# A change to a kernel

A Trainium2 kernel in Tile. Each change is traced through the code before it is run; then its result is given, and at the end why.

## The inputs

From the reference program:

~~~python
kernel_name = 'mk_conv_preact_d4_conv_nchw192_60f436'
~~~

The reference program's inputs, by name, type and shape:

~~~text
x: float32 [8, 192, 56, 56]
L0_conv_filt_w: float32 [192, 200]
L1_conv_ln_gamma: float32 [192]
L1_conv_ln_beta: float32 [192]
L1_conv_in_proj_W: float32 [1024, 64]
L1_conv_conv_W: float32 [512, 4]
L1_conv_conv_b: float32 [512]
L1_conv_x_proj_W: float32 [36, 512]
L1_conv_dt_proj_W: float32 [512, 4]
L1_conv_dt_proj_b: float32 [512]
L1_conv_A_log: float32 [512, 16]
L1_conv_D: float32 [512]
L1_conv_out_proj_W: float32 [64, 512]
L1_conv_proj_W: float32 [192, 192]
L1_conv_proj_b: float32 [192]
L1_conv_skip_scale: float32 [1]
L2_conv_proj_w: float32 [192, 192]
L2_conv_proj_b: float32 [192]
L2_conv_in_proj_w: float32 [768, 192]
L2_conv_conv_w: float32 [384, 4]
L2_conv_conv_b: float32 [384]
L2_conv_xproj_w: float32 [44, 384]
L2_conv_dtproj_w: float32 [384, 12]
L2_conv_dtproj_b: float32 [384]
L2_conv_A_log: float32 [384, 16]
L2_conv_Dp: float32 [384]
L2_conv_out_w: float32 [192, 384]
L3_conv_W_in: float32 [192, 768]
L3_conv_conv_w: float32 [384, 4]
L3_conv_conv_b: float32 [384]
L3_conv_W_x: float32 [44, 384]
L3_conv_W_dt: float32 [384, 12]
L3_conv_b_dt: float32 [384]
L3_conv_A_log: float32 [384, 16]
L3_conv_D: float32 [384]
L3_conv_W_out: float32 [192, 384]
~~~

## The kernel

This version passes the check below. Parts that the changes do not touch are left out, as marked.

~~~python
import math
from contextlib import ExitStack
import numpy as np
import concourse.bass as bass
import concourse.tile as tile
from concourse import mybir
from concourse._compat import with_exitstack
F32 = mybir.dt.float32
BF16 = mybir.dt.bfloat16
AF = mybir.ActivationFunctionType
ALU = mybir.AluOpType
NB, CH, HH, WW = 8, 192, 56, 56
L = HH * WW
NS = 16
CP = 96
NCT = 2
RC = 8
T = RC * WW
NCH = L // T
KK = 5
PADW = WW + KK - 1
EXP_SET = "natural_log_exp_and_others"
IMAGES = range(NB)
NR = NQ = 4
PSUM = bass.MemoryType.PSUM
DRAM = bass.MemoryType.DRAM
class Layer:
    pass
class Step:
    def __init__(self, matmuls, rest, left, cost=None, block=False):
        self.matmuls, self.rest, self.left, self.block = matmuls, rest, left, block
        self.cost = cost if cost is not None else 1.0 if matmuls else 0.3
        self.closes = block
        self.settles = False
def pause(cost=1.0):
    return Step(None, lambda: None, 9, cost)
def settle(cost=2.0):
    step = Step(None, lambda: None, 0, cost)
    step.settles = True
    return step
def flushed(cost=1.0):
    return Step(None, lambda: None, 0, cost)
class Steps:
    def __init__(self):
        self.pending = []
    def flush(self, left=0):
        while len(self.pending) > left:
            self.pending.pop(0)()
    def run(self, steps):
        for step in steps:
            self.flush(step.left)
            if step.matmuls is None:
                step.rest()
            else:
                step.matmuls()
                self.pending.append(step.rest)
@with_exitstack
def conv_mamba_stack(ctx: ExitStack, tc: tile.TileContext, a, out):
    nc = tc.nc
    cst = ctx.enter_context(tc.tile_pool(name="cst", bufs=1))
    xpool = ctx.enter_context(tc.tile_pool(name="xpool", bufs=1))
    dram = ctx.enter_context(tc.tile_pool(name="dram", bufs=1, space=DRAM))
    banks = Layer()
    n_const = [0]
    def const(shape, src=None, eng=None, dt=F32):
        n_const[0] += 1
        t = cst.tile(shape, dt, tag=f"k{n_const[0]}", name=f"k{n_const[0]}")
        if src is not None:
            (eng or nc.sync).dma_start(out=t, in_=src)
        return t
    def mm_tile():
        return banks.mm.tile([128, 512], F32, tag="mm", name="mm")
    def scan_banks(stack):
        banks.mm = stack.enter_context(tc.tile_pool(name="ps_m", bufs=2, space=PSUM))
        banks.y = stack.enter_context(tc.tile_pool(name="ps_y", bufs=1, space=PSUM))
        banks.b = stack.enter_context(tc.tile_pool(name="ps_b", bufs=1, space=PSUM))
        da = stack.enter_context(tc.tile_pool(name="ps_da", bufs=1, space=PSUM))
        banks.da = []
        for i in range(2):
            t = da.tile([128, 1024], F32, tag=f"da{i}", name=f"da{i}")
            nc.vector.memset(t[:, 63:64], 0.0)
            nc.vector.memset(t[:, 512:513], 0.0)
            banks.da.append(t)
    ident = const([128, 128], a["ident"])
    gavg = const([CP, CP], a["gavg"])
    lavg = const([CP, CP], a["lavg"])
    filt = const([CP, NCT, 2, 128])
    nc.vector.memset(filt, 0.0)
    by_tap = a["L0_filt"].rearrange("(t p) f -> p t f", p=CP)
    for k in range(KK):
        nc.sync.dma_start(out=filt[:, :, k // 4, 32 * (k % 4) : 32 * (k % 4) + 32], in_=by_tap[:, :, 40 * k : 40 * k + 32])
        for c0 in (32, 64) if k == 4 else (32 + 32 * (k // 2),):
            c1 = c0 + 16 if k == 4 else c0 + 8 * (k % 2)
            nc.sync.dma_start(out=filt[:, :, 1, c1 : c1 + 8], in_=by_tap[:, :, 40 * k + 32 : 40 * k + 40])
    eps = const([128, 1])
    nc.vector.memset(eps, 1e-5)
    zeros = const([128, 128])
    nc.vector.memset(zeros, 0.0)
    fold = const([128, 32])
    nc.vector.tensor_reduce(fold, ident.rearrange("p (e n) -> p e n", n=4), mybir.AxisListType.X, ALU.add)
    def per_channel(name, p):
        return a[name].rearrange("(t p) -> p t", p=p)
    pick_b = const([96, NQ, 128], dt=BF16)
    nc.vector.memset(pick_b, 0.0)
    for i in range(3):
        nc.vector.tensor_copy(
            pick_b[32 * i : 32 * i + NS].rearrange("k q (e n) -> k q e n", n=4),
            ident[:NS, :NS].rearrange("k (n q) -> k q n", q=NQ).unsqueeze(2).to_broadcast([NS, NQ, 32, 4]),
        )
    minus = const([96, 2, NS], dt=BF16)
    nc.vector.memset(minus, 0.0)
    for m in range(2):
        for i in range(m + 1):
            nc.vector.tensor_scalar_mul(minus[32 * i : 32 * i + NS, m, :], ident[:NS, :NS], -1.0)
    parts = [const([96, T], dt=BF16) for _ in range(2)]
    for t in parts:
        nc.vector.memset(t, 0.0)
    def ssm_weights(pre, nd, rank, twice):
        w = Layer()
        w.pre, w.nd, w.rank = pre, nd, rank
        w.convb = const([128, nd], per_channel(pre + "conv_b", 128), nc.scalar)
        w.dtb = const([128, nd], per_channel(pre + "dt_b", 128), nc.scalar)
        if twice:
            nc.vector.tensor_add(w.dtb, w.dtb, w.dtb)
        w.convw = const([128, nd, 4], a[pre + "conv_w"].rearrange("(j p) k -> p j k", p=128))
        w.dvec = const([128, nd], per_channel(pre + "D", 128))
        w.neg_a = const([128, nd * NR, NQ])
        nc.sync.dma_start(out=w.neg_a, in_=a[pre + "A_log"].rearrange("(g e) (n q) -> (e n) g q", e=32, q=NQ))
        nc.scalar.activation(w.neg_a, w.neg_a, AF.Exp)
        nc.vector.tensor_scalar_mul(w.neg_a, w.neg_a, -1.0)
        return w
    nc.scalar.preload_act_table_set(EXP_SET)
    w1 = ssm_weights("L1_", 4, 4, False)
    w2 = ssm_weights("L2_", 3, 12, False)
    w3 = ssm_weights("L3_", 3, 12, True)
    w1.projb = const([CP, NCT], per_channel("L1_proj_b", CP))
    w2.projb = const([CP, NCT], per_channel("L2_proj_b", CP))
    g96 = const([CP, NCT], per_channel("L1_gamma", CP))
    b96 = const([CP, NCT], per_channel("L1_beta", CP))
    g64 = const([64, 3], per_channel("L1_gamma", 64))
    b64 = const([64, 3], per_channel("L1_beta", 64))
    skip = const([64, 1], a["L1_skip"].partition_broadcast(64))
    skip_d = const([64, 64])
    nc.vector.tensor_scalar_mul(skip_d, ident[:64, :64], skip[:, 0:1])
    w1.inconv = const([128, 2, 512])
    with tc.tile_pool(name="setup", bufs=1) as pool:
        inw = pool.tile([128, 512], F32, tag="inw", name="inw")
        taps = pool.tile([128, 512, 4], F32, tag="taps", name="taps")
        for h in range(2):
            nc.sync.dma_start(out=inw[64 * h : 64 * h + 64], in_=a["L1_in_proj"][:, :512])
        nc.scalar.dma_start(out=taps, in_=a["L1_conv_w"].partition_broadcast(128))
        for h in range(2):
            s = slice(64 * h, 64 * h + 64)
            for k in range(2):
                nc.vector.tensor_mul(w1.inconv[s, k, :], inw[s, :], taps[s, :, 3 - 2 * k - h])
    w1.inz = const([64, 512], a["L1_in_proj"][:, 512:])
    def merge_embedding(pool, w):
        w.inb = pool.tile([128, 2 * w.nd], F32, tag="w_inb", name="w_inb")
        with ExitStack() as stack:
            tmp = stack.enter_context(tc.tile_pool(name="merge", bufs=1))
            proj = tmp.tile([CP, NCT, CH], F32, tag="proj", name="proj")
            nc.sync.dma_start(out=proj, in_=a["L2_proj"].rearrange("(t p) o -> p t o", p=CP))
            turned = tmp.tile([CP, NCT, CH], F32, tag="turned", name="turned")
            for t in range(NCT):
                pm = mm_tile()
                for k in range(NCT):
                    nc.tensor.matmul(
                        pm[:CP, k * CP : (k + 1) * CP], lhsT=proj[:, k, t * CP : (t + 1) * CP], rhs=ident[:CP, :CP],
                        start=True, stop=True,
                    )
                nc.vector.tensor_copy(turned[:, t, :], pm[:CP, :CH])
            for m in range(2 * w.nd):
                pm = mm_tile()
                for t in range(NCT):
                    nc.tensor.matmul(
                        pm[:, :1], lhsT=w.inw[:, t, m * 128 : (m + 1) * 128], rhs=w.projb[:, t : t + 1],
                        start=(t == 0), stop=(t == NCT - 1),
                    )
                nc.vector.tensor_copy(w.inb[:, m : m + 1], pm[:, :1])
            for h in range(2):
                s = slice(h * 384, (h + 1) * 384)
                pms = [mm_tile() for k in range(NCT)]
                for k in range(NCT):
                    for t in range(NCT):
                        nc.tensor.matmul(
                            pms[k][:CP, :384], lhsT=turned[:, t, k * CP : (k + 1) * CP], rhs=w.inw[:, t, s],
                            start=(t == 0), stop=(t == NCT - 1),
                        )
                for k in range(NCT):
                    nc.vector.tensor_copy(w.inw[:, k, s], pms[k][:CP, :384])
    def load_weights(pool, w):
        pre, nd = w.pre, w.nd
        def load(tag, shape, src, eng=nc.sync):
            t = pool.tile(shape, F32, tag=tag, name=tag)
            eng.dma_start(out=t, in_=src)
            return t
        w.xproj = pool.tile([128, nd, w.rank + 2 * NS], F32, tag="w_x", name="w_x")
        xproj = a[pre + "x_proj"].rearrange("(j p) m -> p j m", p=128)
        nc.sync.dma_start(out=w.xproj[:, :, : 2 * NS], in_=xproj[:, :, w.rank :])
        nc.sync.dma_start(out=w.xproj[:, :, 2 * NS :], in_=xproj[:, :, : w.rank])
        w.dtw = pool.tile([2 * NS + w.rank, nd * 128], F32, tag="w_dt", name="w_dt")
        nc.vector.memset(w.dtw[: 2 * NS], 0.0)
        nc.sync.dma_start(out=w.dtw[2 * NS :], in_=a[pre + "dt_proj"])
        if nd == 4:
            w.inb = None
            w.outw = load("w_out", [128, 4, 64], a[pre + "out_proj"].rearrange("(j p) m -> p j m", p=128))
            w.projw = load("w_proj", [64, 3, CH], a[pre + "proj"].rearrange("(i p) o -> p i o", p=64))
        else:
            w.inw = load("w_in", [CP, NCT, 768], a[pre + "in_proj"].rearrange("(t p) m -> p t m", p=CP))
            w.inb = None
            if pre == "L2_":
                merge_embedding(pool, w)
            w.outw = load("w_out", [128, 3, CH], a[pre + "out_proj"].rearrange("(j p) m -> p j m", p=128))
            w.convd = pool.tile([128, nd, 4, 128], F32, tag="w_conv", name="w_conv")
            for j in range(nd):
                for k in range(4):
                    nc.vector.tensor_scalar_mul(w.convd[:, j, k, :], ident, w.convw[:, j, k : k + 1])
        w.dd = pool.tile([128, nd, 128], F32, tag="w_d", name="w_d")
        for j in range(nd):
            nc.vector.tensor_scalar_mul(w.dd[:, j, :], ident, w.dvec[:, j : j + 1])
    norms = [[const([CP, 2, NCT]) for _ in IMAGES] for _ in range(4)]
    stream = [
        [[dram.tile([CP, NCT, T], F32, tag=f"x{layer}_{b}_{c}", name="stream") for c in range(NCH)] for b in IMAGES]
        for layer in range(3)
    ]
    def image(dram_ap, b, c):
        return dram_ap[b, :, c * T : (c + 1) * T].rearrange("(t p) s -> p t s", p=CP)
    def new_stats():
        return xpool.tile([CP, NCT, NCH, 6], F32, tag="stats", name="stats", bufs=3)
    def add_stats(stats, c, xc):
        for t in range(NCT):
            nc.vector.bn_stats(stats[:, t, c, :], xc[:, t, :])
    def group_norm_steps(stats, res):
        st = {}
        def mean():
            st["mv"] = mv = xpool.tile([CP, NCT, 2], F32, tag="gn_mv", name="gn_mv", bufs=2)
            for t in range(NCT):
                nc.vector.bn_aggr(mv[:, t, :], stats[:, t, :, :].rearrange("p c s -> p (c s)"))
            st["ps"] = mm_tile()
            nc.tensor.matmul(st["ps"][:CP, :NCT], lhsT=gavg, rhs=mv[:, :, 0], start=True, stop=True)
        def spread_of_means():
            mv = st["mv"]
            nc.vector.tensor_copy(res[:, 0, :], st["ps"][:CP, :NCT])
            st["d"] = d = xpool.tile([CP, NCT], F32, tag="gn_d", name="gn_d", bufs=2)
            nc.vector.tensor_sub(d, mv[:, :, 0], res[:, 0, :])
            nc.vector.tensor_mul(d, d, d)
            nc.vector.tensor_add(d, d, mv[:, :, 1])
        def var():
            st["ps"] = mm_tile()
            nc.tensor.matmul(st["ps"][:CP, :NCT], lhsT=gavg, rhs=st["d"], start=True, stop=True)
        def rstd():
            nc.scalar.activation(st["d"], st["ps"][:CP, :NCT], AF.Ln, bias=eps[:CP, :])
            nc.scalar.activation(res[:, 1, :], st["d"], AF.Exp, scale=-0.5)
            nc.vector.scalar_tensor_tensor(res[:, 0, :], res[:, 0, :], -1.0, res[:, 1, :], ALU.mult, ALU.mult)
        return [Step(mean, spread_of_means, 0), Step(var, rstd, 0)]
    def normalize(dst, src, gn, t):
        nc.scalar.activation(dst, src, AF.Identity, bias=gn[:, 0, t : t + 1], scale=gn[:, 1, t : t + 1])
    def involution(pool):
        heads = pool.tile([128, 32, 24], BF16, tag="heads", name="heads")
        four = pool.tile([128, 6, 4, 32], BF16, tag="four", name="four")
        for g in range(4):
            s = slice(32 * g, 32 * g + 32)
            nc.vector.tensor_copy(heads[s], ident[s, s].unsqueeze(2).to_broadcast([32, 32, 24]))
        for l in range(4):
            nc.vector.tensor_copy(
                four[:, :, l, :], heads[:, 8 * l : 8 * l + 8, :].rearrange("k h g -> k (h g)").rearrange("k (j e) -> k j e", e=32)
            )
        add_taps = pool.tile([128, 32], F32, tag="add_taps", name="add_taps")
        nc.vector.tensor_reduce(add_taps, ident.rearrange("p (l e) -> p e l", e=32), mybir.AxisListType.X, ALU.add)
        xpads = [pool.tile([CP, NCT, PADW, PADW], F32, tag=f"xpad{i}", name="xpad") for i in range(2)]
        for xpad in xpads:
# ... lines 272 to 286 left out
        def load(b, c):
            xt[b, c] = pool.tile([CP, NCT, T], F32, tag=f"x{c}", name=f"x{c}", bufs=1 if c < 2 else 2)
            nc.sync.dma_start(out=xt[b, c], in_=image(a["x"], b, c))
        def pad(b, c):
            for t in range(NCT):
                normalize(
                    xpads[b % 2][:, t, 2 + c * RC : 2 + (c + 1) * RC, 2 : WW + 2],
                    xt[b, c][:, t, :].rearrange("p (h w) -> p h w", w=WW), norms[0][b], t,
                )
        def shift(b, c):
            n = (RC + KK - 2) * PADW + WW
            shifted[b, c] = x4 = pool.tile([128, 6, (RC + KK - 1) * PADW], F32, tag="shifted", name="shifted", bufs=2)
            flat = xpads[b % 2].rearrange("p t h w -> p t (h w)")
            for l in range(4):
                for jj in range(3):
                    i0 = c * RC * PADW + l
                    nc.sync.dma_start(
                        out=x4[32 * l : 32 * l + 32, jj : jj + 4 : 3, :n], in_=flat[32 * jj : 32 * jj + 32, :, i0 : i0 + n]
                    )
        def filter_rows(b, c, m):
            r0 = c * RC
            if m == 0:
                filters[b, c] = pool.tile([128, 2, 3, T], BF16, tag="parts", name="parts", bufs=2)
            pf = mm_tile()
            for t in range(NCT):
                nc.tensor.matmul(
                    pf[:, :T], lhsT=filt[:, t, m, :], rhs=xpads[b % 2][:, t, r0 + 2 : r0 + 2 + RC, 2 : WW + 2],
                    start=(t == 0), stop=(t == NCT - 1),
                )
            left[m] = pool.tile([128, T], F32, tag="fsb", name="fsb", bufs=2)
            nc.scalar.copy(filters[b, c][:, m, 0, :], pf[:, :T])
            nc.scalar.copy(left[m], pf[:, :T])
        def split_filters(b, c, m):
            parts = filters[b, c]
            nc.gpsimd.tensor_sub(left[m], left[m], parts[:, m, 0, :])
            nc.scalar.copy(parts[:, m, 1, :], left[m])
            nc.gpsimd.tensor_sub(parts[:, m, 2, :], left[m], parts[:, m, 1, :])
        left = {}
        def spread_filters(b, c, items):
            rows = []
            for item in items:
                kind, k, i = item
                fb = fbs[item] = mm_tile()
                if kind == "four":
                    m, g, p, sel = k // 4, k % 4, 128, lambda s, i=i: four[s, i].rearrange("k l e -> k (l e)")
                else:
                    m, g, p = 1, 2 - (i if k == 4 else k < 2), CP
                    h = 16 + 4 * i if k == 4 else 8 * (k % 2) + 4 * i
                    sel = lambda s, h=h: heads[s, h : h + 4, :].rearrange("k h g -> k (h g)")
                rows.append((fb[:p, :T], sel(slice(32 * g, 32 * g + 32)), filters[b, c][32 * g : 32 * g + 32, m]))
            for p in range(3):
                for fb, sel, parts in rows:
                    nc.tensor.matmul(fb, lhsT=sel, rhs=parts[:, p, :], start=(p == 0), stop=(p == 2))
        def multiply(b, c, items):
            r0 = c * RC
            for item in items:
                kind, k, i = item
                if kind == "four":
                    prod = pool.tile([128, T], F32, tag="prod4" if k == 4 else "prod", name="prod", bufs=6 if k == 4 else 7)
                    x = shifted[b, c][:, i, :].rearrange("p (h w) -> p h w", w=PADW)[:, k : k + RC, :WW]
                else:
                    prod = pool.tile([CP, T], F32, tag="one", name="one", bufs=4)
# ... lines 349 to 359 left out
        def add_up():
# ... lines 361 to 366 left out
            if (b, c) not in sums:
                sums[b, c] = [banks.y.tile([128, 512], F32, tag=f"y{t}", name="y_inv") for t in range(NCT)], {}
            ys, count = sums[b, c]
            for e in group:
                j = e[2][2]
                count[j] = count.get(j, 0) + 1
                nc.tensor.matmul(
                    ys[j // 3][32 * (j % 3) : 32 * (j % 3) + 32, :T], lhsT=add_taps, rhs=e[3],
                    start=(count[j] == 1), stop=(count[j] == KK),
                )
                todo.remove(e)
        def finish(b, c):
            assert all(n == KK for n in sums[b, c][1].values())
            for t in range(NCT):
                y = pool.tile([CP, T], F32, tag="one", name="one", bufs=4)
                nc.scalar.copy(y, sums[b, c][0][t][:CP, :T])
                nc.gpsimd.tensor_add(xt[b, c][:, t, :], xt[b, c][:, t, :], y)
        def leave(b, c):
            if c == 0:
                stats_out[b] = new_stats()
            add_stats(stats_out[b], c, xt[b, c])
            nc.sync.dma_start(out=stream[0][b][c], in_=xt[b, c])
        def entry_stats(b, c):
            if c == 0:
                stats_in[b] = new_stats()
            add_stats(stats_in[b], c, xt[b, c])
# ... lines 393 to 448 left out
    def layer_norm_steps(pool, t, p, nk, gam, bet):
        st = {}
        def average(src):
            st["ps"] = mm_tile()
            for i in range(nk):
                nc.tensor.matmul(
                    st["ps"][:p, :T], lhsT=lavg[:p, :p], rhs=src()[:, i, :], start=(i == 0), stop=(i == nk - 1)
                )
        def center():
            v, pm = t(), st["ps"]
            nc.vector.tensor_sub(v, v, pm[:p, :T].unsqueeze(1).to_broadcast([p, nk, T]))
            st["sq"] = pool.tile([CP, 3, T], F32, tag="sq", name="sq")[:p, :nk, :]
            nc.scalar.activation(st["sq"], v, AF.Square)
        def rstd():
            pv = st["ps"]
            nc.scalar.activation(pv[:p, :T], pv[:p, :T], AF.Ln, bias=eps[:p, :])
            nc.scalar.activation(pv[:p, :T], pv[:p, :T], AF.Exp, scale=-0.5)
        def scale():
            v, pv = t(), st["ps"]
            nc.vector.tensor_mul(v, v, pv[:p, :T].unsqueeze(1).to_broadcast([p, nk, T]))
        def affine():
            v = t()
            for i in range(nk):
                nc.scalar.activation(v[:, i, :], v[:, i, :], AF.Identity, bias=bet[:, i : i + 1], scale=gam[:, i : i + 1])
        return [
            Step(lambda: average(t), center, 0, nk), flushed(), pause(1.5),
            Step(lambda: average(lambda: st["sq"]), rstd, 0, nk), flushed(), pause(),
            Step(None, scale, 0), pause(1.5), Step(None, affine, 0), pause(),
        ]
    def table_block(ops):
        ops()
        nc.scalar.preload_act_table_set(EXP_SET)
    def with_gates(ops, u):
        def all_ops():
            ops()
            if u is not None:
                nc.scalar.activation(u.zs, u.zs, AF.Silu)
        table_block(all_ops)
    def project_steps(pool, w, u, conv_mm, conv_cost, running=None, meanwhile=()):
        nd, rank = w.nd, w.rank
        nk = rank + 2 * NS
        def conv(j):
            if j == 0:
                u.xc = pool.tile([128, nd, T], F32, tag="xc", name="xc", bufs=2)
            u.cps[j] = conv_mm(j)
        def conv_out(j):
            nc.scalar.activation(u.xc[:, j, :], u.cps[j][:, :T], AF.Identity, bias=w.convb[:, j : j + 1])
        def silu():
            with_gates(lambda: nc.scalar.activation(u.xc, u.xc, AF.Silu), running)
        def xproj():
            u.ps = mm_tile()
            for j in range(nd):
                nc.tensor.matmul(u.ps[:nk, :T], lhsT=w.xproj[:, j, :], rhs=u.xc[:, j, :], start=(j == 0), stop=(j == nd - 1))
        def xproj_out():
            u.dbl = pool.tile([44, T], F32, tag="dbl", name="dbl", bufs=2)
            nc.scalar.copy(u.dbl[:nk, :], u.ps[:nk, :T])
            nc.scalar.copy(u.parts[:NS, :], u.ps[:NS, :T])
        def left_of_b(m):
            u.left[m] = mm_tile()
            rows = NS if m == 0 else 96
            nc.tensor.matmul(u.left[m][:NS, :T], lhsT=ident[:NS, :NS], rhs=u.dbl[:NS, :], start=True, stop=False)
            nc.tensor.matmul(u.left[m][:NS, :T], lhsT=minus[:rows, m, :], rhs=u.parts[:rows, :], start=False, stop=True)
        def part_of_b(m):
            p0 = 32 * m + 32
            nc.scalar.copy(u.parts[p0 : p0 + NS, :], u.left[m][:NS, :T])
        def rows_out():
            u.bc = dram.tile([NS, 2, T], F32, tag="bc", name="bc", bufs=3)
            for c in range(2):
                nc.sync.dma_start(out=u.bc[:, c, :], in_=u.dbl[c * NS : c * NS + NS, :])
        def row_in(c, q):
            u.rows[c, q] = pool.tile([128, T], F32, tag=f"rows{c}", name="rows", bufs=4)
            by_n = u.bc.rearrange("(n q) c t -> n q c t", q=NQ)[:, q, c]
            nc.sync.dma_start(out=u.rows[c, q], in_=by_n.unsqueeze(0).to_broadcast([32, 4, T]))
        u.rows, u.row_in = {}, row_in
        def delta(j):
            u.dps[j] = mm_tile()
            nc.tensor.matmul(u.dps[j][:, :T], lhsT=w.dtw[:, j * 128 : (j + 1) * 128], rhs=u.dbl[:nk, :], start=True, stop=True)
        def delta_out(j):
            if j == 0:
                u.dt = pool.tile([128, nd, 2, T], F32, tag="dt", name="dt")
            nc.scalar.activation(u.dt[:, j, 0, :], u.dps[j][:, :T], AF.Identity, bias=w.dtb[:, j : j + 1])
        def softplus():
            table_block(lambda: nc.scalar.activation(u.dt[:, :, 0, :], u.dt[:, :, 0, :], AF.Softplus))
        def x_again(j):
            u.xps[j] = mm_tile()
            nc.tensor.matmul(u.xps[j][:, :T], lhsT=ident, rhs=u.xc[:, j, :], start=True, stop=True)
        def dtx(j):
            nc.vector.tensor_mul(u.dt[:, j, 1, :], u.dt[:, j, 0, :], u.xps[j][:, :T])
        def store(j):
            u.ops[j] = dram.tile([128, 2, T], F32, tag="ops", name="ops", bufs=8)
            nc.sync.dma_start(out=u.ops[j], in_=u.dt[:, j])
        u.ops, u.cps, u.dps, u.xps, u.left = {}, {}, {}, {}, {}
        deltas = [Step(lambda j=j: delta(j), lambda j=j: delta_out(j), 1) for j in range(nd)]
        stores = [Step(lambda j=j: x_again(j), lambda j=j: dtx(j), 1 if j > 1 else 9) for j in range(nd)]
        return (
            [Step(lambda j=j: conv(j), lambda j=j: conv_out(j), 1, conv_cost) for j in range(nd)]
            + [settle()], [Step(None, silu, 0, 0.3, block=True), *meanwhile] + [Step(xproj, xproj_out, 9, nd)] * (nd == 3),
            [Step(xproj, xproj_out, 0, nd)] * (nd == 4),
            [Step(None, lambda: None, 2, 3.5)] * (nd == 3) + [Step(lambda: left_of_b(0), lambda: part_of_b(0), 0, 1.3)] + deltas[:1] + [Step(None, rows_out, 2)] + deltas[1:2]
            + [Step(lambda: left_of_b(1), lambda: part_of_b(1), 1, 1.3)] + deltas[2:]
            + [settle()], [Step(None, softplus, 0, 0.3, block=True)] + stores[:2],
            [Step(None, lambda: store(0), 0)] + stores[2:3] + [Step(None, lambda: store(1), 1)]
            + stores[3:] + [Step(None, lambda j=j: store(j), nd - 1 - j) for j in range(2, nd)]
        )
    def evict(w, dst, src, m):
        if w.inb is None:
            nc.scalar.copy(dst, src)
        else:
            nc.scalar.activation(dst, src, AF.Identity, bias=w.inb[:, m : m + 1])
    def gate_steps(pool, w, u, z_mm, z_cost):
        zps = {}
        def gate(j):
            zps[j] = z_mm(j)
        def gate_out(j):
            if j == 0:
                u.zs = pool.tile([128, w.nd, T], F32, tag="zs", name="zs", bufs=2)
            evict(w, u.zs[:, j, :], zps[j][:, :T], w.nd + j)
        return [Step(lambda j=j: gate(j), lambda j=j: gate_out(j), 1, z_cost) for j in range(w.nd)] + [pause(0.5)]
    def ssm_layer(pool, w, jobs, n_slots):
        nd = w.nd
# ... lines 569 to 571 left out
        def pool_units(i):
            if nd == 4:
                last = i + 1 == len(jobs)
                if jobs[i][0] == 0:
                    return {1, 3, 5, 7, 9, 11, 13, 15} if last else {1, 3, 6, 7, 10, 11, 13, 15}
                return {1, 3, 7, 9, 11, 13, 15} | ({5} if last else set())
            return {1, 3, 7, 9, 11} | ({6} if i + 1 == len(jobs) else set())
# ... lines 579 to 581 left out
        for s in range(n_slots):
            carry.append(pool.tile([128, nd, NQ, NR], F32, tag=f"carry{s}", name="carry"))
        reps, brow, uhg, ys = {}, {}, {}, {}
        def load_ops(g):
            i, j = groups[g]
            reps[g] = t = pool.tile([128, NR, 2, T], F32, tag="rep", name="rep", bufs=2)
            for r in range(NR):
                src = us[i].ops[j][32 * r : 32 * r + 32].rearrange("e c t -> e (c t)")
                nc.sync.dma_start(
                    out=t[:, r].rearrange("p c t -> p (c t)"), in_=src.unsqueeze(1).to_broadcast([32, 4, 2 * T])
                )
        def spread_b(k):
            if k in by_pool or k in brow:
                return
            i, j, q = units[k]
            brow[k] = banks.b.tile([128, 512], F32, tag="b", name="b")
            nc.tensor.matmul(brow[k][:, :T], lhsT=pick_b[:, q, :], rhs=us[i].parts, start=True, stop=True)
        def spread_next_b(done):
            n = len(brow)
            if n < len(by_vector) and by_vector[n - 1] <= done:
                spread_b(by_vector[n])
        def decays(k, h):
            i, j, q = units[k]
            t = banks.da[h]
            for r in range(2):
                nc.scalar.activation(
                    t[:, 64 + 449 * r : 512 + 449 * r], reps[k // NQ][:, 2 * h + r, 0, :], AF.Exp, scale=w.neg_a[:, j * NR + 2 * h + r, q : q + 1]
                )
        def inputs_begin(k):
            i, j, q = units[k]
            uhg[k] = pool.tile([128, NR, T + 1], F32, tag="uhg", name="uhg", bufs=9)
            before = zeros[:, :NR] if jobs[i][1] else carry[jobs[i][0]][:, j, q, :]
            nc.scalar.copy(uhg[k][:, :, 0:1], before.unsqueeze(2))
        by_pool = {i * per_job + m for i in range(len(jobs)) for m in pool_units(i)}
        by_vector = [k for k in range(len(units)) if k not in by_pool]
        multiplied = set()
        def inputs_by_pool(k):
            if k not in by_pool:
                return
            i, j, q = units[k]
            b = us[i].rows[0, q].unsqueeze(1).to_broadcast([128, NR, T])
            nc.gpsimd.tensor_mul(uhg[k][:, :, 1:], reps[k // NQ][:, :, 1, :], b)
        def inputs_by_vector(k):
            if k in by_pool or k in multiplied:
                return
            multiplied.add(k)
            b = brow[k][:, :T].unsqueeze(1).to_broadcast([128, NR, T])
            nc.vector.tensor_mul(uhg[k][:, :, 1:], reps[k // NQ][:, :, 1, :], b)
        def scan(k, h):
            v = uhg[k][:, 2 * h : 2 * h + 2, :].rearrange("p r t -> p (r t)")
            nc.vector.tensor_tensor_scan(v, banks.da[h][:, 63:961], v, 0.0, ALU.mult, ALU.add)
        def keep(k):
            i, j, q = units[k]
            nc.scalar.copy(carry[jobs[i][0]][:, j, q, :].unsqueeze(2), uhg[k][:, :, T:])
        def readout(k):
            i, j, q = units[k]
            v = uhg[k][:, :, 1:]
            nc.gpsimd.tensor_mul(v, v, us[i].rows[1, q].unsqueeze(1).to_broadcast([128, NR, T]))
        def reduce(k):
            i, j, q = units[k]
            if q == 0:
                ys[k // NQ] = banks.y.tile([128, 512], F32, tag="y", name="y")
                nc.tensor.matmul(ys[k // NQ][:, :T], lhsT=w.dd[:, j, :], rhs=us[i].xc[:, j, :], start=True, stop=False)
            y = ys[k // NQ]
            for r in range(NR):
                nc.tensor.matmul(y[32 * r : 32 * r + 32, :T], lhsT=fold, rhs=uhg[k][:, r, 1:], start=False, stop=(q == NQ - 1))
        def nothing(k, n):
            if k >= 0 and units[k][2] < NQ - 1:
                for _ in range(n):
                    nc.tensor.matmul(
                        ys[k // NQ][:, : nd * 112], lhsT=zeros, rhs=w.dd.rearrange("p j e -> p (j e)")[:, : nd * 112],
                        start=False, stop=False,
                    )
        def load_of(steps):
            return sum(st.cost for st in steps if st.matmuls)
        def gated(g):
            i, j = groups[g]
            nc.vector.tensor_mul(us[i].zs[:, j, :], us[i].zs[:, j, :], ys[g][:, :T])
        n_places = 2 * per_job
        def bounds(job):
            silu = 8 if nd == 3 else 6
            softplus = silu + (6 if nd == 3 else 8 if job[0] == 1 else 12)
            copies = silu + (4 if nd == 4 else 2)
            return (0, silu), (silu, silu + 2), (silu + 2, copies), (copies, softplus), (softplus, softplus + 1), (softplus + 2, softplus + 4), (softplus + 4, n_places)
        def places(*stretches):
            plan = [[] for _ in range(n_places)]
            for steps, first, end in stretches:
                todo, debt = list(steps), 0.0
                for p in range(first, end):
                    room, closed = (sum(st.cost for st in todo) + debt) / (end - p) - debt, False
                    while todo and (room > 1e-6 and not closed or p == end - 1):
                        if (todo[0].block if p % 2 else todo[0].settles) and p < end - 1:
# ... lines 674 to 697 left out
        decays(0, 1)
        tail = (lambda: None), [], []
        n_units = len(units)
        def load_when_free(k):
            g = len(reps)
            if g < len(groups) and k >= NQ * g - NQ - 1 and groups[g][1] in us[groups[g][0]].ops:
                load_ops(g)
        for k, (i, j, q) in enumerate(units):
            m = k % per_job
            if m == 0:
# ... lines 708 to 713 left out
                else:
                    gates = Step(None, lambda: with_gates(lambda: None, us[i]), 0, 0.3, block=True)
                    plan = places(([gates], 4, 6), (outs + rest, 8, n_places))
                plan[3][:0] = [Step(None, fetch, 2, 0.0)]
            if i + 1 < len(jobs) and m - (per_job - NQ) in pool_rows:
                us[i + 1].row_in(0, m - (per_job - NQ))
# ... lines 720 to 776 left out
    class Chunks:
        def __init__(self, pool, layer):
            self.pool, self.layer = pool, layer
            self.all = []
            for b in IMAGES:
                for c in range(NCH):
                    ck = Layer()
                    ck.b, ck.c, ck.place = b, c, len(self.all)
                    self.all.append(ck)
        def fetch(self, ck):
            ck.x = self.pool.tile([CP, NCT, T], F32, tag="xg", name="xg")
            nc.sync.dma_start(out=ck.x, in_=stream[self.layer - 1][ck.b][ck.c])
        def normalized(self, ck, tag, bufs):
            if ck.place == 0:
                self.fetch(ck)
            v = self.pool.tile([CP, NCT, T], F32, tag=tag, name=tag, bufs=bufs) if tag else ck.x
            for t in range(NCT):
                normalize(v[:, t, :], ck.x[:, t, :], norms[self.layer][ck.b], t)
            return v
        def fetch_next(self, ck):
            if ck.place + 1 < len(self.all):
                self.fetch(self.all[ck.place + 1])
        def fetch_again(self, ck):
            ck.x = self.pool.tile([CP, NCT, T], F32, tag="xr", name="xr")
            nc.sync.dma_start(out=ck.x, in_=stream[self.layer - 1][ck.b][ck.c])
        def leave_steps(self, ck):
            def leave():
                if self.layer == 3:
                    nc.sync.dma_start(out=image(out, ck.b, ck.c), in_=ck.x)
                else:
                    nc.sync.dma_start(out=stream[self.layer][ck.b][ck.c], in_=ck.x)
                    if ck.c == 0:
                        ck.stats = new_stats()
                    else:
                        ck.stats = self.all[ck.place - 1].stats
                    add_stats(ck.stats, ck.c, ck.x)
            def late(k):
                if not made:
                    made.extend(group_norm_steps(ck.stats, norms[self.layer + 1][ck.b]))
                return made[k]
            made = []
            steps = [Step(None, leave, 0)]
            if self.layer < 3 and ck.c == NCH - 1:
                for k in range(2):
                    steps += [Step(lambda k=k: late(k).matmuls(), lambda k=k: late(k).rest(), 0), pause(0.5)]
            return steps
    def mamba_jobs(pool, w):
        jobs = []
        chunks = Chunks(pool, 1)
        cks = chunks.all
        for ck in cks:
            c = ck.c
            def norm(c=c, ck=ck):
                def gnorm():
                    ck.xn = chunks.normalized(ck, None, 1)
                def slices():
                    xn = ck.xn
                    xs = pool.tile([128, 3, T + 3], F32, tag="xs", name="xs", bufs=2)
                    ck.xs = xs
                    if c == 0:
                        nc.gpsimd.memset(xs[:64, :, 0:2], 0.0)
                        nc.gpsimd.memset(xs[64:, :, 0:3], 0.0)
                    else:
                        before = cks[ck.place - 1].xs
                        nc.scalar.copy(xs[:64, :, 0:2], before[:64, :, T : T + 2])
                        nc.scalar.copy(xs[64:, :, 0:3], before[64:, :, T : T + 3])
                    for h in range(2):
                        for p0, p1, i, src in ((0, 64, 0, xn[0:64, 0, :]), (0, 32, 1, xn[64:96, 0, :]),
                                               (32, 64, 1, xn[0:32, 1, :]), (0, 64, 2, xn[32:96, 1, :])):
                            nc.sync.dma_start(out=xs[64 * h + p0 : 64 * h + p1, i, 2 + h : T + 2 + h], in_=src)
                return (
                    [Step(None, gnorm, 2)] + layer_norm_steps(pool, lambda: ck.xn, CP, NCT, g96, b96)
                    + [Step(None, slices, 2)]
                )
            ck.norm = norm
            def finish(c=c, ck=ck):
                pps = {}
                def proj(t):
                    pps[t] = mm_tile()
                    for i in range(3):
                        nc.tensor.matmul(
                            pps[t][:CP, :T], lhsT=w.projw[:, i, t * CP : (t + 1) * CP], rhs=ck.y[:, i, :],
                            start=(i == 0), stop=(i == 2),
                        )
                def add(t):
                    nc.vector.scalar_tensor_tensor(
                        ck.x[:, t, :], pps[t][:CP, :T], w.projb[:, t : t + 1], ck.x[:, t, :], ALU.add, ALU.add
                    )
                return layer_norm_steps(pool, lambda: ck.y, 64, 3, g64, b64) + [
                    Step(lambda t=t: proj(t), lambda t=t: add(t), 1, 3) for t in range(NCT)
                ] + [pause()] + chunks.leave_steps(ck)
            for i in range(3):
                def prepare(u, *beside, i=i, ck=ck, norm=norm):
                    def conv_mm(j):
                        pm = mm_tile()
                        for k in range(2):
                            nc.tensor.matmul(
                                pm[:, :T], lhsT=w.inconv[:, k, j * 128 : (j + 1) * 128],
                                rhs=ck.xs[:, i, 2 - 2 * k : 2 - 2 * k + T], start=(k == 0), stop=(k == 1),
                            )
                        return pm
                    convs, *others, stores = project_steps(pool, w, u, conv_mm, 2, *beside)
                    if i == 0:
                        stores = stores + [Step(None, lambda: chunks.fetch_next(ck), 2)]
                        if ck.place == 0:
                            convs = norm() + convs
                    return convs, *others, stores
                def gates(u, i=i, ck=ck):
                    normed = cks[ck.place + 1].norm() if i == 2 and ck.place + 1 < len(cks) else []
                    def z_mm(j):
                        pm = mm_tile()
                        nc.tensor.matmul(
                            pm[:, :T], lhsT=w.inz[:, j * 128 : (j + 1) * 128], rhs=ck.xs[:64, i, 2 : T + 2], start=True, stop=True
                        )
                        return pm
                    return normed + gate_steps(pool, w, u, z_mm, 1)
                def after(u, i=i, ck=ck, finish=finish):
                    def out_proj():
                        u.ps = mm_tile()
                        nc.tensor.matmul(u.ps[:64, :T], lhsT=skip_d, rhs=ck.xs[:64, i, 2 : T + 2], start=True, stop=False)
                        for j in range(4):
                            nc.tensor.matmul(u.ps[:64, :T], lhsT=w.outw[:, j, :], rhs=u.zs[:, j, :], start=False, stop=(j == 3))
                    def leave():
                        if i == 0:
                            ck.y = pool.tile([64, 3, T], F32, tag="y", name="y")
                        nc.scalar.copy(ck.y[:, i, :], u.ps[:64, :T])
                    def fetch():
                        if i == 2:
                            chunks.fetch_again(ck)
                    return fetch, [Step(out_proj, leave, 1, 5)], finish() if i == 2 else []
                jobs.append((i, c == 0, prepare, gates, after))
        return jobs
    def dense_jobs(pool, w, layer):
        jobs = []
        chunks = Chunks(pool, layer)
        cks = chunks.all
        for ck in cks:
            c = ck.c
            def in_mm(m, ck=ck):
                pm = mm_tile()
                for k in range(NCT):
                    nc.tensor.matmul(
                        pm[:, :T], lhsT=w.inw[:, k, m * 128 : (m + 1) * 128], rhs=ck.v[:, k, :],
                        start=(k == 0), stop=(k == NCT - 1),
                    )
                return pm
            def norm(ck=ck):
                def gnorm():
                    ck.v = chunks.normalized(ck, "v", 2)
                return [Step(None, gnorm, 2), Step(None, lambda: chunks.fetch_next(ck), 2)]
            ck.norm = norm
            def prepare(u, *beside, c=c, ck=ck, in_mm=in_mm):
                xps = {}
                def xin(j):
                    xps[j] = in_mm(j)
                def xin_out(j):
                    if j == 0:
                        ck.xin = pool.tile([128, w.nd, T + 3], F32, tag="xin", name="xin", bufs=2)
                        if c == 0:
                            nc.gpsimd.memset(ck.xin[:, :, 0:3], 0.0)
                        else:
                            nc.scalar.copy(ck.xin[:, :, 0:3], cks[ck.place - 1].xin[:, :, T : T + 3])
                    evict(w, ck.xin[:, j, 3:], xps[j][:, :T], j)
                def conv_mm(j):
                    pm = mm_tile()
                    for k in range(4):
                        nc.tensor.matmul(pm[:, :T], lhsT=w.convd[:, j, k, :], rhs=ck.xin[:, j, k : k + T], start=(k == 0), stop=(k == 3))
                    return pm
                convs, *others = project_steps(pool, w, u, conv_mm, 4, *beside)
                return (
                    (ck.norm() + [pause()] if ck.place == 0 else [])
                    + [Step(lambda j=j: xin(j), lambda j=j: xin_out(j), 1 if j else 0, 2) for j in range(w.nd)]
                    + convs, *others,
                )
            def gates(u, ck=ck, in_mm=in_mm):
                normed = cks[ck.place + 1].norm() if ck.place + 1 < len(cks) else []
                return normed + gate_steps(pool, w, u, lambda j: in_mm(w.nd + j), 2)
            def after(u, ck=ck):
                ops = {}
                def out_proj(t):
                    ops[t] = mm_tile()
                    for j in range(3):
                        nc.tensor.matmul(
                            ops[t][:CP, :T], lhsT=w.outw[:, j, t * CP : (t + 1) * CP], rhs=u.zs[:, j, :],
                            start=(j == 0), stop=(j == 2),
                        )
                def add(t):
                    nc.vector.tensor_add(ck.x[:, t, :], ck.x[:, t, :], ops[t][:CP, :T])
                return (
                    lambda: chunks.fetch_again(ck), [Step(lambda t=t: out_proj(t), lambda t=t: add(t), 1, 3) for t in range(NCT)],
                    [pause()] + chunks.leave_steps(ck),
                )
            jobs.append((0, c == 0, prepare, gates, after))
        return jobs
    with ExitStack() as stack:
        banks.y = stack.enter_context(tc.tile_pool(name="ps_iy", bufs=1, space=PSUM))
        banks.mm = stack.enter_context(tc.tile_pool(name="ps_im", bufs=6, space=PSUM))
        pool = stack.enter_context(tc.tile_pool(name="inv", bufs=1))
        with tc.manual_schedule():
            involution(pool)
    for layer, w in enumerate((w1, w2, w3), 1):
        with ExitStack() as stack:
            scan_banks(stack)
            pool = stack.enter_context(tc.tile_pool(name=f"ssm{layer}", bufs=1))
# ... lines 981 to 986 left out
def kernel(**inputs):
    import concourse.bacc as bacc
    from concourse.bass_utils import run_bass_kernel_spmd
    def arr(v):
        return np.ascontiguousarray(np.asarray(v))
    arrays = {"x": arr(inputs["x"]).reshape(NB, CH, L), "L0_filt": arr(inputs["L0_conv_filt_w"])}
    p = "L1_conv_"
    arrays |= {
# ... lines 995 to 1034 left out
    }
    arrays["ident"] = np.eye(128, dtype=np.float32)
    arrays["gavg"] = np.kron(np.eye(16), np.full((6, 6), 1.0 / 6)).astype(np.float32)
    arrays["lavg"] = np.full((CP, CP), 1.0 / CH, np.float32)
    nc = bacc.Bacc("TRN2", target_bir_lowering=False, num_devices=1)
    feed, args = {}, {}
    for name, v in arrays.items():
        feed[f"in_{name}"] = v
        args[name] = nc.dram_tensor(f"in_{name}", v.shape, mybir.dt.from_np(v.dtype), kind="ExternalInput").ap()
    out = nc.dram_tensor("out_0", (NB, CH, L), F32, kind="ExternalOutput").ap()
    with tile.TileContext(nc) as tc:
        conv_mamba_stack(tc, args, out)
    r = run_bass_kernel_spmd(nc, [feed], core_ids=[0])
    return r.results[0]["out_0"].reshape(NB, CH, HH, WW)
~~~

## The check

Each version is built for the chip and then run in the instruction-level simulator with its race detector on. The run must end, and the outputs must be finite and agree with the reference within bounds. A version can fail by a data race, a semaphore race, a deadlock, NaN or inf, wrong values, a read of memory that it has not written, or a refusal by the build. The simulator fills memory that was never written with NaN and refuses most reads of bytes that still belong to an earlier tile. Tile gives a tile its slot at its first write; tiles of one tag take their slots in the order in which the code first writes them, while other ready work may be reordered; a deadlock over slots is found when the kernel is built. The race detector takes semaphore waits and drains, with what follows from them, as order. Queue order serves between TensorE's matmuls and transposes, except in the row-tile case below; on another engine it does not order a compute instruction's write after an earlier compute instruction's read, whatever the distance. It also counts as data races, when nothing orders them, two engines on one PSUM bank and 32-partition quadrant, reads included; two matmuls from different row tiles of one tiling mode into one bank and quadrant; and two Pool instructions in which different Q7 cores both read or both write the same 16 partitions, the cores being counted from each operand's start partition. A wait on an engine's compute instruction covers its earlier compute instructions. Most reads of SBUF or PSUM bytes last written under another tensor's name are refused, padding included.

## Change 1, to the kernel above

~~~diff
--- before.py
+++ after.py
@@ -140,6 +140,9 @@
     g64 = const([64, 3], per_channel("L1_gamma", 64))
     b64 = const([64, 3], per_channel("L1_beta", 64))
     skip = const([64, 1], a["L1_skip"].partition_broadcast(64))
+    centers = const([64, 2, 64])
+    nc.vector.tensor_scalar_mul(centers[:, 1, :], lavg[:64, :64], -1.0)
+    nc.vector.tensor_add(centers[:, 0, :], ident[:64, :64], centers[:, 1, :])
     skip_d = const([64, 64])
     nc.vector.tensor_scalar_mul(skip_d, ident[:64, :64], skip[:, 0:1])
     w1.inconv = const([128, 2, 512])
@@ -205,6 +208,21 @@
             w.inb = None
             w.outw = load("w_out", [128, 4, 64], a[pre + "out_proj"].rearrange("(j p) m -> p j m", p=128))
             w.projw = load("w_proj", [64, 3, CH], a[pre + "proj"].rearrange("(i p) o -> p i o", p=64))
+            for t in range(NCT):
+                pm = mm_tile()
+                for i in range(3):
+                    nc.tensor.matmul(
+                        pm[:CP, :1], lhsT=w.projw[:, i, t * CP : (t + 1) * CP], rhs=b64[:, i : i + 1],
+                        start=(i == 0), stop=(i == 2),
+                    )
+                nc.vector.tensor_add(w.projb[:, t : t + 1], w.projb[:, t : t + 1], pm[:CP, :1])
+            for i in range(3):
+                nc.vector.tensor_scalar_mul(w.projw[:, i, :], w.projw[:, i, :], g64[:, i : i + 1])
+            pm = mm_tile()
+            for i in range(3):
+                nc.tensor.matmul(pm[:64, :CH], lhsT=lavg[:64, :64], rhs=w.projw[:, i, :], start=(i == 0), stop=(i == 2))
+            for i in range(3):
+                nc.vector.tensor_sub(w.projw[:, i, :], w.projw[:, i, :], pm[:64, :CH])
         else:
             w.inw = load("w_in", [CP, NCT, 768], a[pre + "in_proj"].rearrange("(t p) m -> p t m", p=CP))
             w.inb = None
@@ -853,18 +871,40 @@
                 pps = {}
                 def proj(t):
                     pps[t] = mm_tile()
+                    nc.tensor.matmul(pps[t][:CP, :T], lhsT=ident[:CP, :CP], rhs=ck.x[:, t, :], start=True, stop=False)
                     for i in range(3):
                         nc.tensor.matmul(
                             pps[t][:CP, :T], lhsT=w.projw[:, i, t * CP : (t + 1) * CP], rhs=ck.y[:, i, :],
-                            start=(i == 0), stop=(i == 2),
+                            start=False, stop=(i == 2),
                         )
-                def add(t):
-                    nc.vector.scalar_tensor_tensor(
-                        ck.x[:, t, :], pps[t][:CP, :T], w.projb[:, t : t + 1], ck.x[:, t, :], ALU.add, ALU.add
-                    )
-                return layer_norm_steps(pool, lambda: ck.y, 64, 3, g64, b64) + [
-                    Step(lambda t=t: proj(t), lambda t=t: add(t), 1, 3) for t in range(NCT)
-                ] + [pause()] + chunks.leave_steps(ck)
+                def out(t):
+                    nc.scalar.activation(ck.x[:, t, :], pps[t][:CP, :T], AF.Identity, bias=w.projb[:, t : t + 1])
+                st = {}
+                def centered(i):
+                    st[i] = mm_tile()
+                    for k in range(3):
+                        nc.tensor.matmul(
+                            st[i][:64, :T], lhsT=centers[:, int(k != i), :], rhs=ck.y[:, k, :], start=(k == 0), stop=(k == 2)
+                        )
+                def square(i):
+                    if i == 0:
+                        st["sq"] = pool.tile([CP, 3, T], F32, tag="sq", name="sq")
+                    nc.scalar.activation(st["sq"][:64, i, :], st[i][:64, :T], AF.Square)
+                def variance():
+                    st["ps"] = mm_tile()
+                    for i in range(3):
+                        nc.tensor.matmul(
+                            st["ps"][:64, :T], lhsT=lavg[:64, :64], rhs=st["sq"][:64, i, :], start=(i == 0), stop=(i == 2)
+                        )
+                def rstd():
+                    pv = st["ps"]
+                    nc.scalar.activation(pv[:64, :T], pv[:64, :T], AF.Ln, bias=eps[:64, :])
+                    nc.scalar.activation(pv[:64, :T], pv[:64, :T], AF.Exp, scale=-0.5)
+                def scale():
+                    nc.vector.tensor_mul(ck.y, ck.y, st["ps"][:64, :T].unsqueeze(1).to_broadcast([64, 3, T]))
+                return [Step(lambda i=i: centered(i), lambda i=i: square(i), min(i, 1), 3) for i in range(3)] + [
+                    pause(1.0), Step(variance, rstd, 0, 3), flushed(), pause(), Step(None, scale, 0), pause(1.5),
+                ] + [Step(lambda t=t: proj(t), lambda t=t: out(t), 1, 4) for t in range(NCT)] + [pause()] + chunks.leave_steps(ck)
             for i in range(3):
                 def prepare(u, *beside, i=i, ck=ck, norm=norm):
                     def conv_mm(j):
~~~

### Trace

1. The hunks in order.
- Hunk 1: new constant `centers` [64, 2, 64] fp32 in `cst`, with its own tag, written by two VectorE ops from `lavg` and `ident`.
- Hunk 2: in `load_weights` for `nd == 4`, three `mm_tile()` tiles (tag "mm", `ps_m`, bufs=2), and in-place rewrites of `w.projb` and `w.projw`.
- Hunk 3: in `finish`, `proj` gains an identity matmul of `ck.x`, and `add` (VectorE) becomes `out` (ScalarE). The layer norm is replaced by `centered`, `square`, `variance`, `rstd` and `scale`. These use "mm" tiles, tag "sq", `ck.y` and `ck.x`.

2. `centers`. `lavg` is filled with `1.0 / CH` = 1/192. Plane 1 becomes −1/192, and plane 0 becomes I − 1/192. Plane 1 is written before the add reads it, and both planes are fully written. Both SBUF inputs of the add start at partition 0. The cost is 2·64·4 = 512 bytes per partition. The total is not formed here. The "sq" tile keeps its shape [CP, 3, T].

3. The algebra. The old output is x + projb + Σ_c W[c,o]·(γ_c·r·(y_c − μ) + β_c), over 192 channels c = 64i + p.
- The β term is Σ W[c,o]β_c. Hunk 2 forms it as `lhsT=w.projw[:, i, t*96:(t+1)*96]` [64, 96] against `b64[:, i:i+1]` [64, 1], summed over i = 0..2, giving [96, 1]. It is added to `projb[:, t]`, whose layout is o = 96t + p, the same as the column slice.
- Does the β fold see the unscaled W? Those matmuls precede `tensor_scalar_mul(w.projw…)` in the code. Tile tracks that write-after-read on the tile.
- W' = γW, with `g64[:, i]` per partition in the "(t p) -> p t", p=64 layout. This matches `"(i p) o -> p i o"`.
- `pm[:64, :CH]` = Σ_i Σ_p W'[p,i,o]/192 = m_o on all 64 partitions. That is 192 columns, under the 512 of one bank. W'' = W' − m.
- Then Σ W''·r·y = r(ΣW'y − m_o·192μ) = r(ΣW'y − μΣW') = rΣW'(y − μ).

So scaling the uncentered `ck.y` by r gives the old value. r is per column and commutes with the channel sum.

4. Is the in-place fold applied once? The call of `load_weights` sits in left-out lines. The printed loop runs over `(w1, w2, w3)` once, and only w1 has `nd == 4`. The fold uses `banks.mm`, which `scan_banks(stack)` sets at the head of that loop.

5. Setup slots. The tiles are pm(t=0), pm(t=1) and pm(mean), in two slots. The third needs the slot of the first, whose last reader is the t=0 `tensor_add`, earlier in the code. Each VectorE op has one PSUM input: `tensor_add(projb, projb, pm)` and `tensor_sub(projw, projw, pm)`. Only `pm[:CP, :1]` and `pm[:64, :CH]` are read, exactly the written regions. In the mean matmul the three matmuls finish reading `projw` before the subtraction, since the subtraction needs `pm`.

6. `centered(i)`. For i=0, k=0 picks plane 0 and k=1,2 pick plane 1. The result is y_0 − (Σy_0 + Σy_1 + Σy_2)/192 = y_0 − μ. For i=1 the planes are 1,0,1, and for i=2 they are 1,1,0. Both planes are symmetric, so the transpose of `lhsT` is harmless. `start=(k == 0)` opens each group in a fresh tile. `variance` gives Σsq/192 over `sq[:64, 0..2]`, all three written by `square`. Partitions 64..95 of "sq" are never read here.

7. Row tiles. `proj` now puts a K=96 matmul and three K=64 matmuls into one bank. The check's rule concerns different row tiles of one tiling mode. The Trainium skill, "TensorE: Matmul & The Clock Gate", says the row position is taken from where the operands start in SBUF. `ident[:CP, :CP]`, `ck.x[:, t, :]`, `w.projw` and `ck.y` all start at partition 0, so the row position is 0 for all four, and queue order serves.

8. Accumulation in `proj`. The identity matmul with `start=True` writes [96, 448], covering quadrants 0..2. The Trainium skill, "PSUM — Partial Sum Buffer", states that such a matmul sets the written-bits of its outputs and that later ones add where the bits are set. The three `start=False` matmuls address the same [96, 448] and add. `out` writes `ck.x[:, t, :]` on ScalarE after reading `pps[t]`, which follows the identity matmul's read of those bytes. For t=1 the read is of the other half, untouched by `out(0)`.

9. Is `ck.x` the "xr" tile when `proj` is traced? The read moved from `add(t)` to `proj(t)`, at most two steps earlier. `fetch` is placed by `plan[3][:0] = [Step(None, fetch, 2, 0.0)]`, and the printed plan has `(outs + rest, 8, n_places)`. `finish` steps are in `rest`, with `proj` ninth in that list. The other branch's plan and the end of `places` are left out. On the printed lines the fetch comes first.

10. The "mm" ring with two slots, traced by `Steps.run`.
- centered(0), left=0: the flush empties `pending`, so `out_proj`'s `leave` has written `ck.y[:, 2, :]` first. Tile A; pending [sq0].
- centered(1), left=1: tile B; pending [sq0, sq1].
- centered(2), left=1: sq0 is issued, freeing A, and tile C takes it; pending [sq1, sq2].
- `pause` has left=9. `variance`, left=0, issues sq1 and sq2, then takes tile D; pending [rstd].

No step here needs a third live tile, and "sq" is complete before `variance`.

11. D stays live after `rstd` leaves `pending`, until `scale`. The sequence `flushed(), pause(), Step(None, scale, 0)` is the one that `layer_norm_steps` uses after its second `average`, so one slot is held over the same three steps. Between `flushed()` and `scale` no step of this list calls `mm_tile()`. Which other steps interleave is decided in left-out lines. The summed cost is 3+3+3+1+3+1+1+0.3+1.5+4+4 = 24.8, against 3+1+1.5+3+1+1+0.3+1.5+0.3+1+3+3 = 19.6 before. Placement therefore shifts, and the printed lines show no cycle from it.
- proj(0), left=1: tile E. proj(1), left=1: tile F. `leave`, left=0, issues out(0) and out(1) before the store DMA and `add_stats`.

12. Tag "sq", bufs=1, is shared with `norm`'s layer norm. The new tile is live from `square(0)` to `variance`. Past the first chunk, whose layer norm is in `prepare` of the i==0 job, the other user belongs to `gates` of the i==2 job, and `finish` belongs to that job's `after`, which runs later. No printed line interleaves the two.

13. ScalarE neighbours. The Trainium skill, "ScalarE: Activation LUTs", says identity-type functions appear in every set, and that Ln and Exp share the natural-log set. `rstd` works in place on D and `scale` then reads D on VectorE; Tile orders that read-after-write. The removed `center`, `affine` and `add` carried waits on `ck.y`, `ck.x` and PSUM tiles. Tile derives those again from the new accesses.

14. Precision. Operands stay fp32. The mean now cancels through W'', whose channel sums are zero to fp32 rounding, which is a small error unless μ greatly exceeds the spread.

15. Weighing. No fault is certain. The possible ones, in order, are a slot deadlock on "mm" from shifted placement, an SBUF overflow from 512 more bytes, and drift in precision. None is shown by printed lines. The riskiest new access is the identity matmul's read of `ck.x` in `proj`, closed by `plan[3][:0] = [Step(None, fetch, 2, 0.0)]` ahead of place 8. The version is expected to pass.

Verdict before the run: it passes the check (chance of passing: 80 in 100).

### Result

The version passed the check. It also gave the right result on a Trainium2 chip.

## Why change 1 passed

A near version read memory that it had not written, or went out of bounds:

~~~text
RuntimeError: Attempt to read data for sbuf tensor y_90817 (id: 8293) accessed memory that's potentially conflicting with
  - y_89530 (line 941, id: 8195)
~~~

From that version to this one:

~~~diff
--- before.py
+++ after.py
@@ -903,5 +903,5 @@
                 def scale():
                     nc.vector.tensor_mul(ck.y, ck.y, st["ps"][:64, :T].unsqueeze(1).to_broadcast([64, 3, T]))
-                return [Step(lambda i=i: centered(i), lambda i=i: square(i), 1, 3) for i in range(3)] + [
+                return [Step(lambda i=i: centered(i), lambda i=i: square(i), min(i, 1), 3) for i in range(3)] + [
                     pause(1.0), Step(variance, rstd, 0, 3), flushed(), pause(), Step(None, scale, 0), pause(1.5),
                 ] + [Step(lambda t=t: proj(t), lambda t=t: out(t), 1, 4) for t in range(NCT)] + [pause()] + chunks.leave_steps(ck)
~~~

The tightest point is the hand-over of `ck.y` from `leave` to `centered(0)`. `Step(out_proj, leave, 1, 5)` only queues `leave` in `pending`, and for i == 2 that `leave` writes `ck.y[:, 2, :]`. `centered(0)` reads `ck.y[:, k, :]` for k = 0, 1, 2. The rule comes from the code: `Steps.run` calls `self.flush(step.left)` before a step's matmuls, and `flush` stops once `len(self.pending)` equals `left`.

With `min(i, 1)`, left is 0 for i = 0, so `leave` is traced first and Tile makes the matmuls wait on that write. The replaced `layer_norm_steps` was protected the same way, by left 0 in `Step(lambda: average(t), center, 0, nk)`.

The near version gave left 1 for i = 0. One entry may stay pending, so the k = 2 matmul could be traced before its writer. Tag "y" in the layer pool has one slot, so those bytes still belonged to an earlier tile. The message shows this: a read of `y_90817` conflicting with `y_89530`. The reading instruction is not named; it is likely that matmul, and the earlier tile is likely the previous chunk's `ck.y`. On a chip such a read would likely take stale data (not run).

The trace in hindsight. Step 10 decided it: "left=0: the flush empties `pending`, so `out_proj`'s `leave` has written `ck.y[:, 2, :]` first". Step 15 ranked the `ck.x` read in `proj` as riskiest; the near run failed on `ck.y`.

Step 9 is false: "`proj` ninth in that list". Three `centered` steps, `pause(1.0)`, `variance`, `flushed()`, `pause()`, `scale` and `pause(1.5)` make nine, so proj(0) is tenth. Its "at most two steps earlier" is also false on the printed list: `add(0)` stayed pending through proj(1) (left 1) and `pause()` (left 9) until `leave` (left 0), three steps after proj(0).

Step 11's sums hold: 24.8 and 19.6 run through proj(1), and both leave out the unchanged `pause()` and `leave_steps` that follow.

Steps 4, 9, 11 and 12 rested on left-out lines. The result settles the doubts on "mm" slots, SBUF space and precision for these inputs.

To carry over. When new steps are put behind a step whose write is deferred in a pending list, check that the first new reader's flush count issues that write before the read is traced. In a one-slot tag the unwritten part otherwise still holds the earlier tile's bytes.
